# A change to a kernel

A Trainium2 kernel in raw Bass. Each change is traced through the code before it is run; then its result is given, and at the end why.

## The kernel

This version passes the check below.

~~~python
from contextlib import ExitStack
import numpy as np
import concourse.bass as bass
from concourse import mybir
ACT = mybir.ActivationFunctionType
ALU = mybir.AluOpType
F32 = mybir.dt.float32
F32R = mybir.dt.float32r
I32 = mybir.dt.int32
P = 128
NUM_TABLES = 26
F = NUM_TABLES + 1
LOOKED_UP = (8, 12, 17, 19, 20, 22, 24, 26)
GATHERED = [f for f in range(1, F) if f not in LOOKED_UP]
GROUP = 4
PARTS = 2
def evenly_spaced(features, most):
    runs = []
    for f in features:
        run = runs[-1] if runs else []
        if run and len(run) < most and (len(run) == 1 or f - run[-1] == run[-1] - run[-2]):
            run.append(f)
        else:
            runs.append([f])
    return runs
GROUPS = evenly_spaced(GATHERED, GROUP)
NG = len(GROUPS)
NL = len(LOOKED_UP)
SET = NL // 2
assert NL % 4 == 0
PLACES = []
for k in range(2):
    n, copies = SET * k, []
    for run in evenly_spaced(LOOKED_UP[SET * k:SET * (k + 1)], SET):
        copies.append((n, run))
        n += len(run)
    PLACES.append(copies)
NPLACES = sum(len(copies) for copies in PLACES)
QUAD = 32
NQUAD = P // QUAD
HALVES = 2
PER_QUAD = P // HALVES // NQUAD
PAIR = 2 * P
WIDE = 2 * PAIR
SLOTS = 4
RUNS = 3
RUN = -(-WIDE // RUNS)
assert RUNS * RUN == WIDE + 1
CHUNKS = 3
TRIPLES = []
ZROWS = 0
for t in range(0, F - 1, CHUNKS):
    TRIPLES.append((t, t + 1, ZROWS, F - 1 - t))
    ZROWS += F - 1 - t
assert ZROWS <= P
LAST_PACKS = {"sp": [x for n, x in enumerate(TRIPLES) if n % 3 < 2],
              "pool": [x for n, x in enumerate(TRIPLES) if n % 3 == 2]}
def tower(nc, bottomT, ids, ids_looked, tables, W1, b1, W2, b2, W3, out):
    B = bottomT.shape[1]
    TILES = B // P
    NPAIR_TILES = B // PAIR
    NWIDE = B // WIDE
    assert B % WIDE == 0
    H1, H2 = W1.shape[1], W2.shape[1]
    M1, M2 = H1 // P, H2 // P
    chunk_rows = [ZROWS] * CHUNKS + [P]
    NPAIRS = F * (F - 1) // 2
    V = tables[LOOKED_UP[0] - 1].shape[0]
    VCHUNKS = -(-V // P)
    VROWS = V // VCHUNKS
    assert VROWS * VCHUNKS == V and all(tables[f - 1].shape[0] == V for f in LOOKED_UP)
    HALF_CHUNKS = VCHUNKS // 2
    SMALL_SLOTS = F * PAIR // (VCHUNKS * P)
    STAGED_ROWS = VCHUNKS * P // WIDE
    assert VCHUNKS % 2 == 0 and STAGED_ROWS * WIDE == VCHUNKS * P
    assert NL - STAGED_ROWS * (NL - SMALL_SLOTS) > 1
    PACKED = 16 * len(TRIPLES)
    with ExitStack() as ctx:
        def sb(name, shape, dt=F32):
            return ctx.enter_context(nc.sbuf_tensor(name, shape, dt))
        def sem(name):
            return ctx.enter_context(nc.semaphore(name))
        identity = sb("identity", [P, P])
        ids_all = sb("ids_all", [P, TILES, NUM_TABLES], I32)
        ids_now = sb("ids_now", [P, SLOTS, NUM_TABLES], I32)
        rows = [sb(f"rows{p}", [P, len(GATHERED), P]) for p in range(2)]
        embT = sb("embT", [P, PAIR, F])
        row_number_i = sb("row_number_i", [P, VCHUNKS], I32)
        row_number = sb("row_number", [P, VCHUNKS])
        ids_wide = sb("ids_wide", [P, SET, RUNS, RUN + 1], I32)
        onehot = [sb(f"onehot{b}", [P, HALF_CHUNKS, WIDE + 1], F32R) for b in range(2)]
        parts = sb("parts", [P, NL, PARTS, VCHUNKS, P], F32R)
        staged = sb("staged", [P, NL, WIDE])
        bottom = [sb(f"bottom{b}", [P, PAIR]) for b in range(2)]
        gram = sb("gram", [P, F, PAIR])
        in_gram = gram[0:VROWS].rearrange("p f s -> p (f s)")[:, 0:SMALL_SLOTS * VCHUNKS * P].rearrange(
            "p (n c d) -> p n c d", n=SMALL_SLOTS, c=VCHUNKS)
        def small(n):
            if n < SMALL_SLOTS:
                return in_gram[:, n]
            a = NL - STAGED_ROWS * (NL - n)
            return staged[0:VROWS, a:a + STAGED_ROWS, :].rearrange("p n (c d) -> p (n c) d", d=P)
        z = sb("z", [P, CHUNKS, PAIR])
        w1 = sb("w1", [P, CHUNKS + 1, H1])
        w2 = sb("w2", [P, M1, H2])
        w3 = sb("w3", [P, M2])
        bias1 = sb("bias1", [P, M1])
        bias2 = sb("bias2", [P, M2])
        h1 = sb("h1", [P, M1, PAIR])
        h2 = sb("h2", [P, M2, PAIR])
        y = sb("y", [1, PAIR])
        turned = [ctx.enter_context(nc.psum_tensor(f"turned{b}", [P, GROUP, P], F32)) for b in range(2)]
        gram_ps = [ctx.enter_context(nc.psum_tensor(f"gram_ps{h}", [P, PER_QUAD, F], F32)) for h in range(HALVES)]
        looked_ps = [ctx.enter_context(nc.psum_tensor(f"looked_ps{b}", [P, WIDE], F32)) for b in range(2)]
        mlp_ps = [ctx.enter_context(nc.psum_tensor(f"mlp_ps{b}", [P, 512], F32)) for b in range(2)]
        y_ps = mlp_ps[0][0:1, 0:PAIR]
        ids_loaded = sem("ids_loaded")
        bottom_loaded = sem("bottom_loaded")
        weights_loaded = sem("weights_loaded")
        identity_zero = sem("identity_zero")
        identity_ready = sem("identity_ready")
        first_ids_loaded = sem("first_ids_loaded")
        ids_staged = sem("ids_staged")
        tile_begun = sem("tile_begun")
        gathered = [[sem(f"gathered{p}_{g}") for g in range(NG)] for p in range(2)]
        group_turned = sem("group_turned")
        group_placed = sem("group_placed")
        bottom_placed = sem("bottom_placed")
        wide_loaded = [sem(f"wide_loaded{k}") for k in range(SET)]
        numbers_made = sem("numbers_made")
        numbers_ready = sem("numbers_ready")
        small_loaded = [sem(f"small_loaded{n}") for n in range(NL)]
        high_cast = sem("high_cast")
        low_cast = sem("low_cast")
        onehot_built = sem("onehot_built")
        looked_up = sem("looked_up")
        looked_staged = sem("looked_staged")
        lookup_placed = sem("lookup_placed")
        w1_zero = sem("w1_zero")
        gram_done = sem("gram_done")
        gram_moved = sem("gram_moved")
        last_moved = sem("last_moved")
        last_packed = {q: sem(f"last_packed_{q}") for q in LAST_PACKS}
        z_packed = sem("z_packed")
        h1_done = sem("h1_done")
        h1_ready = sem("h1_ready")
        h2_done = sem("h2_done")
        h2_ready = sem("h2_ready")
        y_done = sem("y_done")
        y_ready = sem("y_ready")
        y_stored = sem("y_stored")
        WEIGHT_LOADS = F - 1 + 1 + 4
        LAST = NPAIR_TILES - 1
        FIRST_BY_ACT = range(2)
        LATER_BY_ACT = range(2 + SET, NL)
        AHEAD = 2
        def halves_of(k):
            return [(n, half) for n in range(SET * k, SET * (k + 1)) for half in range(2)]
        def first_turns(n):
            p, slot = n // SET, n % SET
            return [(p, g) for g in range(NG) if 1 + g * (SET - 1) // NG == slot]
        block = ctx.enter_context(nc.Block())
        def move_gram_half(engine, copy, moved, i, p, h, quads):
            engine.wait_ge(gram_done, HALVES * (2 * i + p) + h + 1)
            for c in quads:
                s = P * p + (h * NQUAD + c) * PER_QUAD
                ins = copy(gram[0:F, :, s:s + PER_QUAD],
                           gram_ps[h][QUAD * c:QUAD * c + F, :, :].rearrange("f s g -> f g s"))
            ins.then_inc(moved, 1)
        def place_group(engine, copy, i, p, g):
            features = GROUPS[g]
            n = len(features)
            step = features[1] - features[0] if n > 1 else 1
            engine.wait_ge(group_turned, NG * (2 * i + p) + g + 1)
            copy(embT[:, P * p:P * p + P, features[0]:features[-1] + 1:step],
                 turned[(NG * p + g) % 2][:, 0:n, :].rearrange("p f s -> p s f")).then_inc(group_placed, 1)
        def pack_last(engine, queue):
            engine.wait_ge(h1_done, M1 * LAST)
            engine.wait_ge(last_moved, 2 * HALVES)
            for f, g, row, n in LAST_PACKS[queue]:
                engine.dma_start(z[row:row + n, :, P:PAIR], gram[g:g + n, f:f + CHUNKS, P:PAIR]
                                 ).then_inc(last_packed[queue], 16)
        def load_small(engine, n):
            engine.dma_start(small(n), tables[LOOKED_UP[n] - 1].rearrange("(p c) d -> p c d", p=VROWS)).then_inc(small_loaded[n], 16)
        @block.sync
        def _(sp):
            def load_wide(q, n, first=False):
                if not (first and n < SET):
                    sp.wait_ge(onehot_built, 2 * (NL * q + n - SET + 1))
                sp.dma_start(ids_wide[:, n % SET, :, 0:RUN],
                             ids_looked[0:1, bass.ds(RUNS * RUN * (NL * q + n), RUNS * RUN)]
                             .to_broadcast([P, RUNS * RUN]).rearrange("p (r c) -> p r c", r=RUNS)
                             ).then_inc(wide_loaded[n % SET], 16)
            def load_bottom(i, b):
                sp.dma_start(bottom[b][:], bottomT[:, bass.ds(PAIR * i, PAIR)]).then_inc(bottom_loaded, 16)
            sp.dma_start(ids_now[:], ids[0:SLOTS * P, :].rearrange("(t p) f -> p t f", p=P)
                         ).then_inc(first_ids_loaded, 16)
            for n in range(SET):
                load_wide(0, n, True)
                load_small(sp, len(FIRST_BY_ACT) + n)
            sp.dma_start(ids_all[:], ids.rearrange("(t p) f -> p t f", p=P)).then_inc(ids_loaded, 16)
            for b in range(2):
                load_bottom(b, b)
            for n in range(SET, NL):
                load_wide(0, n, True)
            sp.wait_ge(w1_zero, 1)
            w1_row = 0
            for f in range(F - 1):
                first_f, first_g, row, n = TRIPLES[f // CHUNKS]
                row += f + 1 - first_g
                n = F - 1 - f
                sp.dma_start(w1[row:row + n, f - first_f, :], W1[w1_row:w1_row + n, :]).then_inc(weights_loaded, 16)
                w1_row += n
            sp.dma_start(w1[:, CHUNKS, :], W1[NPAIRS:NPAIRS + P, :]).then_inc(weights_loaded, 16)
            for n in range(SET):
                load_wide(1, n)
            def pack(j, moved, at=0, width=PAIR, b=None, first=False):
                if not first:
                    sp.wait_ge(h1_done, M1 * j)
                    if b is not None:
                        load_bottom(j + 1, b)
                sp.wait_ge(gram_moved, HALVES * moved)
                for f, g, row, n in TRIPLES:
                    sp.dma_start(z[row:row + n, :, at:at + width],
                                 gram[g:g + n, f:f + CHUNKS, at:at + width]).then_inc(z_packed, 16)
            pack(0, 2, first=True)
            for n in range(SET, NL):
                load_wide(1, n)
            with sp.Fori(2, NWIDE) as q:
                for k in range(2):
                    j = 2 * q - 3 + k
                    pack(j, 2 * j + 2, b=k)
                    for n in range(SET * k, SET * (k + 1)):
                        load_wide(q, n)
            for j in range(LAST - 2, LAST):
                pack(j, 2 * j + 2, b=(j + 1) % 2)
            pack(LAST, TILES - 1, 0, P)
            pack_last(sp, "sp")
        @block.gpsimd
        def _(pool):
            pool.memset(identity[:], 0.0).then_inc(identity_zero, 1)
            pool.wait_ge(identity_zero, 1)
            pool.affine_select(out=identity[:], in_=identity[:], compare_op=ALU.not_equal, fill=1.0, base=0,
                               pattern=[[-1, P]], channel_multiplier=1).then_inc(identity_ready, 1)
            pool.iota(row_number_i[:], pattern=[[1, VCHUNKS]], base=0, channel_multiplier=VCHUNKS).then_inc(numbers_made, 1)
            pool.memset(w1[:, 0:CHUNKS, :], 0.0).then_inc(w1_zero, 1)
            def gather(i, p, slot, first=False):
                if first:
                    pool.wait_ge(first_ids_loaded, 16)
                else:
                    pool.wait_ge(group_turned, NG * (2 * i + p - 1))
                pool.sem_inc(tile_begun, 1)
                for g, features in enumerate(GROUPS):
                    for f in features:
                        pool.indirect_dma_start(
                            rows[p][:, GATHERED.index(f), :], None, tables[f - 1],
                            bass.IndirectOffsetOnAxis(ap=ids_now[:, slot, f - 1:f], axis=0),
                        ).then_inc(gathered[p][g], 16)
            for p in range(2):
                gather(0, p, p, True)
            for p in range(2):
                gather(1, p, 2 + p)
            with pool.Fori(1, NPAIR_TILES // 2) as d:
                for e in range(2):
                    for p in range(2):
                        i = 2 * d + e
                        pool.wait_ge(ids_staged, 2 * i + p - SLOTS + 1)
                        gather(i, p, 2 * e + p)
            pack_last(pool, "pool")
        @block.tensor
        def _(pe):
            def look_up(q, n, half, first=False):
                if first and half == 0:
                    pe.wait_ge(low_cast, n + 1)
                pe.wait_ge(onehot_built, 2 * (NL * q + n) + half + 1)
                if half == 0 and not (first and n < 2):
                    pe.wait_ge(looked_staged, NL * q + n - 1)
                for c in range(HALF_CHUNKS):
                    for part in range(PARTS):
                        mm = pe.matmul(looked_ps[n % 2][:], parts[0:VROWS, n, part, HALF_CHUNKS * half + c, :],
                                       onehot[half][0:VROWS, c, 0:WIDE], start=(half == 0 and c == 0 and part == 0),
                                       stop=(half == 1 and c == HALF_CHUNKS - 1 and part == PARTS - 1))
                mm.then_inc(looked_up, 1)
            def turn(i, p, g, first=False):
                b = (NG * p + g) % 2
                pe.wait_ge(gathered[p][g], 16 * len(GROUPS[g]) * (i + 1))
                if not (first and NG * p + g < 2):
                    pe.wait_ge(group_placed, NG * (2 * i + p) + g - 1)
                for k, f in enumerate(GROUPS[g]):
                    mm = pe.transpose(turned[b][:, k, :], rows[p][:, GATHERED.index(f), :], identity[:])
                mm.then_inc(group_turned, 1)
            def grams(i, p, h, first=False):
                pe.wait_ge(group_placed, NG * (2 * i + p + 1))
                pe.wait_ge(bottom_placed, i + 1)
                pe.wait_ge(lookup_placed, NPLACES * (i + 1))
                if not first:
                    pe.wait_ge(gram_moved, HALVES * (2 * i + p - 1) + h + 1)
                for q in range(PER_QUAD):
                    for c in range(NQUAD):
                        e = embT[:, P * p + (h * NQUAD + c) * PER_QUAD + q, :]
                        mm = pe.matmul(gram_ps[h][QUAD * c:QUAD * c + F, q, :], e, e, start=True, stop=True)
                mm.then_inc(gram_done, 1)
            def look_up_phase(i, q=None, k=None):
                halves = halves_of(k) if q is not None else []
                for m in range(max(len(halves), NG)):
                    if k == 0 and m < HALVES:
                        grams(i - 1, 1, m)
                    if m < len(halves):
                        look_up(q, *halves[m])
                    if k != 0 and m < HALVES:
                        grams(i - 1, 1, m)
                    if m < NG:
                        turn(i, 0, m)
            def mlp(j, b, width=PAIR, at=0, grams_of=None, turn_of=None, first=False, last=False):
                if last:
                    for q in LAST_PACKS:
                        pe.wait_ge(last_packed[q], 16 * len(LAST_PACKS[q]))
                else:
                    pe.wait_ge(z_packed, PACKED * (j + 1))
                for m in range(M1):
                    if m == 0 and not first:
                        pe.wait_ge(y_ready, j)
                    if m >= 2:
                        pe.wait_ge(h1_ready, M1 * j + m - 1)
                    for k, n in enumerate(chunk_rows):
                        x = z[0:n, k, at:at + width] if k < CHUNKS else bottom[b][:, at:at + width]
                        mm = pe.matmul(mlp_ps[m % 2][:, 0:width], w1[0:n, k, P * m:P * m + P], x,
                                       start=(k == 0), stop=(k == CHUNKS))
                    mm.then_inc(h1_done, 1)
                    if grams_of is not None and m < HALVES:
                        grams(grams_of, 0, m)
                    if turn_of is not None:
                        turn(turn_of, 1, m)
                for m in range(M2):
                    for k in range(M1):
                        if m == 0:
                            pe.wait_ge(h1_ready, M1 * j + max(k + 1, M1 - 1))
                        mm = pe.matmul(mlp_ps[m % 2][:, 0:width], w2[:, k, P * m:P * m + P], h1[:, k, 0:width],
                                       start=(k == 0), stop=(k == M1 - 1))
                    mm.then_inc(h2_done, 1)
                    if turn_of is not None:
                        for g in range(M1 + m, NG, M2):
                            turn(turn_of, 1, g)
                for k in range(M2):
                    pe.wait_ge(h2_ready, M2 * j + k + 1)
                    mm = pe.matmul(y_ps[:, 0:width], w3[:, k:k + 1], h2[:, k, 0:width], start=(k == 0), stop=(k == M2 - 1))
                mm.then_inc(y_done, 1)
            pe.wait_ge(identity_ready, 1)
            for n in range(NL):
                for half in range(2):
                    look_up(0, n, half, True)
                for p, g in first_turns(n):
                    turn(0, p, g, True)
            for h in range(HALVES):
                grams(0, 0, h, True)
            look_up_phase(1, 1, 0)
            pe.wait_ge(weights_loaded, 16 * WEIGHT_LOADS)
            mlp(0, 0, grams_of=1, turn_of=1, first=True)
            look_up_phase(2, 1, 1)
            mlp(1, 1, grams_of=2, turn_of=2)
            with pe.Fori(2, NWIDE) as q:
                for k in range(2):
                    i = 2 * q - 1 + k
                    look_up_phase(i, q, k)
                    mlp(i - 1, k, grams_of=i, turn_of=i)
            look_up_phase(LAST)
            for h in range(HALVES):
                grams(LAST, 0, h)
            mlp(LAST - 1, 0, turn_of=LAST)
            for h in range(HALVES):
                grams(LAST, 1, h)
            mlp(LAST, 1, P, 0)
            mlp(LAST + 1, 1, P, P, last=True)
        @block.vector
        def _(dve):
            def stage_ids(t, slot):
                dve.tensor_copy(ids_now[:, slot, :], ids_all[:, bass.ds(t, 1), :].rearrange("p a f -> p (a f)")).then_inc(ids_staged, 1)
            def build_onehot(q, n, half, first=False):
                dve.wait_ge(wide_loaded[n % SET], 16 * (2 * q + n // SET + 1))
                if not (first and n == 0):
                    dve.wait_ge(looked_up, 2 * (NL * q + n) + half - 1)
                for c in range(HALF_CHUNKS):
                    k = HALF_CHUNKS * half + c
                    ins = dve.tensor_scalar(onehot[half][:, c, :], ids_wide[:, n % SET, :, 0:RUN],
                                            row_number[:, k:k + 1], None, ALU.is_equal)
                ins.then_inc(onehot_built, 1)
            def place_bottom(i, b, first=False):
                dve.wait_ge(bottom_loaded, 16 * (i + 1))
                if not first:
                    dve.wait_ge(gram_done, 2 * HALVES * i)
                dve.tensor_copy(embT[:, :, 0], bottom[b][:]).then_inc(bottom_placed, 1)
            def place(i, p, g):
                if g == 0:
                    dve.wait_ge(gram_done, HALVES * (2 * i + p - 1))
                place_group(dve, dve.tensor_copy, i, p, g)
            def cast_low(n):
                dve.wait_ge(high_cast, n + 1)
                dve.tensor_tensor(parts[0:VROWS, n, 1], small(n), parts[0:VROWS, n, 0].bitcast(F32),
                                  ALU.subtract).then_inc(low_cast, 1)
            dve.wait_ge(numbers_made, 1)
            dve.tensor_copy(row_number[:], row_number_i[:]).then_inc(numbers_ready, 1)
            dve.wait_ge(numbers_ready, 1)
            for n in range(NL):
                build_onehot(0, n, 0, True)
                cast_low(n)
                build_onehot(0, n, 1, True)
                if n == SET:
                    place_bottom(0, 0, True)
            dve.wait_ge(ids_loaded, 16)
            dve.wait_ge(group_turned, 2 * NG)
            def turn_of_pair(i, b, q=None, k=None, stage=True):
                if stage:
                    for p in range(2):
                        stage_ids(2 * i + 2 + p, 2 * (1 - b) + p)
                halves = halves_of(k) if q is not None else []
                if k == 0:
                    for half in halves[0:AHEAD]:
                        build_onehot(q, *half)
                for m in range(max(len(halves), NG)):
                    if m + AHEAD < len(halves):
                        build_onehot(q, *halves[m + AHEAD])
                    if m < NG:
                        place(i, 0, m)
                place_bottom(i, b)
                for g in range(NG):
                    place(i, 1, g)
                    if k == 0 and 2 <= g < 2 + AHEAD:
                        build_onehot(q, *halves_of(1)[g - 2])
            turn_of_pair(1, 1, 1, 0)
            turn_of_pair(2, 0, 1, 1)
            with dve.Fori(2, NWIDE) as q:
                for k in range(2):
                    turn_of_pair(2 * q - 1 + k, 1 - k, q, k)
            turn_of_pair(LAST, 1, stage=False)
            for h in range(HALVES):
                move_gram_half(dve, dve.tensor_copy, last_moved, LAST, 1, h, range(NQUAD // 2, NQUAD))
        @block.scalar
        def _(act):
            def stage_lookup(q, n, first=False):
                if not first:
                    act.wait_ge(lookup_placed, 2 * NPLACES * q)
                elif n >= NL - STAGED_ROWS * (NL - SMALL_SLOTS):
                    act.wait_ge(low_cast, NL - (NL - 1 - n) // STAGED_ROWS)
                act.wait_ge(looked_up, 2 * (NL * q + n + 1))
                act.copy(staged[:, n, :], looked_ps[n % 2][:]).then_inc(looked_staged, 1)
            def place_lookups(q, b, k):
                act.wait_ge(looked_staged, NL * q + SET * (k + 1))
                for n, features in PLACES[k]:
                    step = features[1] - features[0] if len(features) > 1 else 1
                    act.copy(embT[:, :, features[0]:features[-1] + 1:step],
                             staged[:, n:n + len(features), PAIR * b:PAIR * (b + 1)].rearrange("p n s -> p s n")
                             ).then_inc(lookup_placed, 1)
            def cast_high(n):
                act.wait_ge(small_loaded[n], 16)
                act.copy(parts[0:VROWS, n, 0], small(n)).then_inc(high_cast, 1)
            for n in (*FIRST_BY_ACT, *LATER_BY_ACT):
                load_small(act, n)
            for n in range(2):
                cast_high(n)
            for n in range(NL):
                if n + 2 < NL:
                    cast_high(n + 2)
                stage_lookup(0, n, True)
                for p, g in first_turns(n):
                    place_group(act, act.copy, 0, p, g)
                if n % SET == SET - 1:
                    place_lookups(0, 0, n // SET)
            act.dma_start(w2[:], W2.rearrange("(k p) n -> p k n", p=P)).then_inc(weights_loaded, 16)
            for tile, dram in ((w3, W3), (bias1, b1), (bias2, b2)):
                act.dma_start(tile[:], dram).then_inc(weights_loaded, 16)
            def move_gram(i, p, h, first=False):
                if p == 0 and h == 0 and not first:
                    act.wait_ge(z_packed, PACKED * i)
                move_gram_half(act, act.copy, gram_moved, i, p, h, range(NQUAD))
            def mlp(j, column, width=PAIR, grams_of=None, first=False):
                for m in range(M1):
                    act.wait_ge(h1_done, M1 * j + m + 1)
                    if m == 0 and not first:
                        act.wait_ge(h2_done, M2 * j)
                    act.activation(h1[:, m, 0:width], mlp_ps[m % 2][:, 0:width], ACT.Relu,
                                   bias=bias1[:, m:m + 1]).then_inc(h1_ready, 1)
                    if grams_of is not None and m < HALVES:
                        move_gram(grams_of, 0, m)
                for m in range(M2):
                    act.wait_ge(h2_done, M2 * j + m + 1)
                    if m == 0 and not first:
                        act.wait_ge(y_done, j)
                    act.activation(h2[:, m, 0:width], mlp_ps[m % 2][:, 0:width], ACT.Relu,
                                   bias=bias2[:, m:m + 1]).then_inc(h2_ready, 1)
                act.wait_ge(y_done, j + 1)
                if not first:
                    act.wait_ge(y_stored, 16 * j)
                act.copy(y[:, 0:width], y_ps[:, 0:width]).then_inc(y_ready, 1)
                act.wait_ge(y_ready, j + 1)
                act.dma_start(out[:, bass.ds(column, width)], y[:, 0:width]).then_inc(y_stored, 16)
            def look_up_phase(i, q=None, k=None):
                for h in range(HALVES):
                    move_gram(i - 1, 1, h)
                if k == 1:
                    place_lookups(q, 0, 0)
                    for n in range(SET, NL):
                        stage_lookup(q, n)
                    place_lookups(q, 0, 1)
                else:
                    for m in range(2):
                        place_lookups(q - 1 if q is not None else NWIDE - 1, 1, m)
                    if q is not None:
                        for n in range(SET):
                            stage_lookup(q, n)
            for h in range(HALVES):
                move_gram(0, 0, h, True)
            look_up_phase(1, 1, 0)
            act.wait_ge(weights_loaded, 16 * WEIGHT_LOADS)
            mlp(0, 0, grams_of=1, first=True)
            look_up_phase(2, 1, 1)
            mlp(1, PAIR, grams_of=2)
            with act.Fori(2, NWIDE) as q:
                for k in range(2):
                    i = 2 * q - 1 + k
                    look_up_phase(i, q, k)
                    mlp(i - 1, PAIR * (i - 1), grams_of=i)
            look_up_phase(LAST)
            mlp(LAST - 1, PAIR * (LAST - 1), grams_of=LAST)
            for h in range(HALVES):
                move_gram_half(act, act.copy, last_moved, LAST, 1, h, range(0, NQUAD // 2))
            mlp(LAST, B - PAIR, P)
            mlp(LAST + 1, B - P, P)
            act.wait_ge(y_stored, 16 * (LAST + 2))
def kernel(**inputs):
    import concourse.bacc as bacc
    from concourse.bass_utils import run_bass_kernel_spmd
    nc = bacc.Bacc("TRN2", target_bir_lowering=False, num_devices=1)
    arrays = {}
    def dram(name, a):
        arrays[name] = np.ascontiguousarray(a)
        return nc.dram_tensor(name, arrays[name].shape, mybir.dt.from_np(arrays[name].dtype), kind="ExternalInput").ap()
    bottomT = dram("bottomT", np.asarray(inputs["r_bottom_output"]).T)
    ids = dram("ids", inputs["ids"])
    ids_looked = dram("ids_looked", np.pad(np.asarray(inputs["ids"])[:, [f - 1 for f in LOOKED_UP]].reshape(
        -1, WIDE, NL).transpose(0, 2, 1), ((0, 0), (0, 0), (0, 1))).reshape(1, -1))
    tables = [dram(f"tbl_{n}", inputs[f"tbl_{n}"]) for n in range(NUM_TABLES)]
    W1 = dram("W1", inputs["W_top1"])
    b1 = dram("b1", np.asarray(inputs["b_top1"]).reshape(-1, P).T)
    W2 = dram("W2", inputs["W_top2"])
    b2 = dram("b2", np.asarray(inputs["b_top2"]).reshape(-1, P).T)
    W3 = dram("W3", np.asarray(inputs["W_top3"]).reshape(-1, P).T)
    B = arrays["ids"].shape[0]
    out = nc.dram_tensor("out", (1, B), F32, kind="ExternalOutput").ap()
    tower(nc, bottomT, ids, ids_looked, tables, W1, b1, W2, b2, W3, out)
    r = run_bass_kernel_spmd(nc, [arrays], core_ids=[0])
    return np.asarray(r.results[0]["out"]).reshape(B, 1)
~~~

## The check

Each version is built for the chip and then run in the instruction-level simulator with its race detector on. The run must end, and the outputs must be finite and agree with the reference within bounds. A version can fail by a data race, a semaphore race, a deadlock, NaN or inf, wrong values, a read of memory that it has not written, or a refusal by the build. The simulator fills memory that was never written with NaN and refuses most reads of bytes that still belong to an earlier tile.

## Change 1, to the kernel above

~~~diff
--- before.py
+++ after.py
@@ -10,7 +10,8 @@
 P = 128
 NUM_TABLES = 26
 F = NUM_TABLES + 1
-LOOKED_UP = (8, 12, 17, 19, 20, 22, 24, 26)
+SETS = ((2, 12, 22, 19, 20), (8, 17, 26, 24))
+LOOKED_UP = SETS[0] + SETS[1]
 GATHERED = [f for f in range(1, F) if f not in LOOKED_UP]
 GROUP = 4
 PARTS = 2
@@ -26,16 +27,16 @@
 GROUPS = evenly_spaced(GATHERED, GROUP)
 NG = len(GROUPS)
 NL = len(LOOKED_UP)
-SET = NL // 2
-assert NL % 4 == 0
+FIRST = [0, len(SETS[0]), NL]
+SET_OF = [0] * len(SETS[0]) + [1] * len(SETS[1])
 PLACES = []
 for k in range(2):
-    n, copies = SET * k, []
-    for run in evenly_spaced(LOOKED_UP[SET * k:SET * (k + 1)], SET):
+    n, copies = 0, []
+    for run in evenly_spaced(SETS[k], NL):
         copies.append((n, run))
         n += len(run)
     PLACES.append(copies)
-NPLACES = sum(len(copies) for copies in PLACES)
+NPLACES = 2
 QUAD = 32
 NQUAD = P // QUAD
 HALVES = 2
@@ -43,6 +44,8 @@
 PAIR = 2 * P
 WIDE = 2 * PAIR
 SLOTS = 4
+WIDE_SLOTS = 3
+assert NL % WIDE_SLOTS == 0
 RUNS = 3
 RUN = -(-WIDE // RUNS)
 assert RUNS * RUN == WIDE + 1
@@ -71,9 +74,7 @@
     assert VROWS * VCHUNKS == V and all(tables[f - 1].shape[0] == V for f in LOOKED_UP)
     HALF_CHUNKS = VCHUNKS // 2
     SMALL_SLOTS = F * PAIR // (VCHUNKS * P)
-    STAGED_ROWS = VCHUNKS * P // WIDE
-    assert VCHUNKS % 2 == 0 and STAGED_ROWS * WIDE == VCHUNKS * P
-    assert NL - STAGED_ROWS * (NL - SMALL_SLOTS) > 1
+    assert VCHUNKS % 2 == 0
     PACKED = 16 * len(TRIPLES)
     with ExitStack() as ctx:
         def sb(name, shape, dt=F32):
@@ -87,19 +88,16 @@
         embT = sb("embT", [P, PAIR, F])
         row_number_i = sb("row_number_i", [P, VCHUNKS], I32)
         row_number = sb("row_number", [P, VCHUNKS])
-        ids_wide = sb("ids_wide", [P, SET, RUNS, RUN + 1], I32)
+        ids_wide = sb("ids_wide", [P, WIDE_SLOTS, RUNS, RUN + 1], I32)
         onehot = [sb(f"onehot{b}", [P, HALF_CHUNKS, WIDE + 1], F32R) for b in range(2)]
         parts = sb("parts", [P, NL, PARTS, VCHUNKS, P], F32R)
-        staged = sb("staged", [P, NL, WIDE])
+        staged = [sb("staged0", [P, len(SETS[0]), WIDE]), sb("staged1", [P, len(SETS[1]), PAIR])]
         bottom = [sb(f"bottom{b}", [P, PAIR]) for b in range(2)]
         gram = sb("gram", [P, F, PAIR])
         in_gram = gram[0:VROWS].rearrange("p f s -> p (f s)")[:, 0:SMALL_SLOTS * VCHUNKS * P].rearrange(
             "p (n c d) -> p n c d", n=SMALL_SLOTS, c=VCHUNKS)
         def small(n):
-            if n < SMALL_SLOTS:
-                return in_gram[:, n]
-            a = NL - STAGED_ROWS * (NL - n)
-            return staged[0:VROWS, a:a + STAGED_ROWS, :].rearrange("p n (c d) -> p (n c) d", d=P)
+            return in_gram[:, n % SMALL_SLOTS]
         z = sb("z", [P, CHUNKS, PAIR])
         w1 = sb("w1", [P, CHUNKS + 1, H1])
         w2 = sb("w2", [P, M1, H2])
@@ -126,7 +124,7 @@
         group_turned = sem("group_turned")
         group_placed = sem("group_placed")
         bottom_placed = sem("bottom_placed")
-        wide_loaded = [sem(f"wide_loaded{k}") for k in range(SET)]
+        wide_loaded = [sem(f"wide_loaded{k}") for k in range(WIDE_SLOTS)]
         numbers_made = sem("numbers_made")
         numbers_ready = sem("numbers_ready")
         small_loaded = [sem(f"small_loaded{n}") for n in range(NL)]
@@ -151,14 +149,12 @@
         y_stored = sem("y_stored")
         WEIGHT_LOADS = F - 1 + 1 + 4
         LAST = NPAIR_TILES - 1
-        FIRST_BY_ACT = range(2)
-        LATER_BY_ACT = range(2 + SET, NL)
+        SMALL_BY_ACT = 2
         AHEAD = 2
         def halves_of(k):
-            return [(n, half) for n in range(SET * k, SET * (k + 1)) for half in range(2)]
+            return [(n, half) for n in range(FIRST[k], FIRST[k + 1]) for half in range(2)]
         def first_turns(n):
-            p, slot = n // SET, n % SET
-            return [(p, g) for g in range(NG) if 1 + g * (SET - 1) // NG == slot]
+            return [(p, g) for p in range(2) for g in range(NG) if (1, NL - 4)[p] + g // 2 == n]
         block = ctx.enter_context(nc.Block())
         def move_gram_half(engine, copy, moved, i, p, h, quads):
             engine.wait_ge(gram_done, HALVES * (2 * i + p) + h + 1)
@@ -180,29 +176,30 @@
             for f, g, row, n in LAST_PACKS[queue]:
                 engine.dma_start(z[row:row + n, :, P:PAIR], gram[g:g + n, f:f + CHUNKS, P:PAIR]
                                  ).then_inc(last_packed[queue], 16)
+        def load_wide(engine, q, n):
+            engine.dma_start(ids_wide[:, n % WIDE_SLOTS, :, 0:RUN],
+                             ids_looked[0:1, bass.ds(RUNS * RUN * (NL * q + n), RUNS * RUN)]
+                             .to_broadcast([P, RUNS * RUN]).rearrange("p (r c) -> p r c", r=RUNS)
+                             ).then_inc(wide_loaded[n % WIDE_SLOTS], 16)
         def load_small(engine, n):
             engine.dma_start(small(n), tables[LOOKED_UP[n] - 1].rearrange("(p c) d -> p c d", p=VROWS)).then_inc(small_loaded[n], 16)
         @block.sync
         def _(sp):
-            def load_wide(q, n, first=False):
-                if not (first and n < SET):
-                    sp.wait_ge(onehot_built, 2 * (NL * q + n - SET + 1))
-                sp.dma_start(ids_wide[:, n % SET, :, 0:RUN],
-                             ids_looked[0:1, bass.ds(RUNS * RUN * (NL * q + n), RUNS * RUN)]
-                             .to_broadcast([P, RUNS * RUN]).rearrange("p (r c) -> p r c", r=RUNS)
-                             ).then_inc(wide_loaded[n % SET], 16)
             def load_bottom(i, b):
                 sp.dma_start(bottom[b][:], bottomT[:, bass.ds(PAIR * i, PAIR)]).then_inc(bottom_loaded, 16)
             sp.dma_start(ids_now[:], ids[0:SLOTS * P, :].rearrange("(t p) f -> p t f", p=P)
                          ).then_inc(first_ids_loaded, 16)
-            for n in range(SET):
-                load_wide(0, n, True)
-                load_small(sp, len(FIRST_BY_ACT) + n)
+            for n in range(WIDE_SLOTS):
+                load_wide(sp, 0, n)
+                load_small(sp, SMALL_BY_ACT + n)
+            for n in range(SMALL_BY_ACT + WIDE_SLOTS, SMALL_SLOTS):
+                load_small(sp, n)
             sp.dma_start(ids_all[:], ids.rearrange("(t p) f -> p t f", p=P)).then_inc(ids_loaded, 16)
             for b in range(2):
                 load_bottom(b, b)
-            for n in range(SET, NL):
-                load_wide(0, n, True)
+            for n in range(SMALL_SLOTS, NL):
+                sp.wait_ge(low_cast, n - SMALL_SLOTS + 1)
+                load_small(sp, n)
             sp.wait_ge(w1_zero, 1)
             w1_row = 0
             for f in range(F - 1):
@@ -212,8 +209,6 @@
                 sp.dma_start(w1[row:row + n, f - first_f, :], W1[w1_row:w1_row + n, :]).then_inc(weights_loaded, 16)
                 w1_row += n
             sp.dma_start(w1[:, CHUNKS, :], W1[NPAIRS:NPAIRS + P, :]).then_inc(weights_loaded, 16)
-            for n in range(SET):
-                load_wide(1, n)
             def pack(j, moved, at=0, width=PAIR, b=None, first=False):
                 if not first:
                     sp.wait_ge(h1_done, M1 * j)
@@ -224,14 +219,10 @@
                     sp.dma_start(z[row:row + n, :, at:at + width],
                                  gram[g:g + n, f:f + CHUNKS, at:at + width]).then_inc(z_packed, 16)
             pack(0, 2, first=True)
-            for n in range(SET, NL):
-                load_wide(1, n)
             with sp.Fori(2, NWIDE) as q:
                 for k in range(2):
                     j = 2 * q - 3 + k
                     pack(j, 2 * j + 2, b=k)
-                    for n in range(SET * k, SET * (k + 1)):
-                        load_wide(q, n)
             for j in range(LAST - 2, LAST):
                 pack(j, 2 * j + 2, b=(j + 1) % 2)
             pack(LAST, TILES - 1, 0, P)
@@ -274,7 +265,7 @@
                     pe.wait_ge(low_cast, n + 1)
                 pe.wait_ge(onehot_built, 2 * (NL * q + n) + half + 1)
                 if half == 0 and not (first and n < 2):
-                    pe.wait_ge(looked_staged, NL * q + n - 1)
+                    pe.wait_ge(looked_staged, NL * q + n - (1 if n > 0 else 0))
                 for c in range(HALF_CHUNKS):
                     for part in range(PARTS):
                         mm = pe.matmul(looked_ps[n % 2][:], parts[0:VROWS, n, part, HALF_CHUNKS * half + c, :],
@@ -376,16 +367,16 @@
             def stage_ids(t, slot):
                 dve.tensor_copy(ids_now[:, slot, :], ids_all[:, bass.ds(t, 1), :].rearrange("p a f -> p (a f)")).then_inc(ids_staged, 1)
             def build_onehot(q, n, half, first=False):
-                dve.wait_ge(wide_loaded[n % SET], 16 * (2 * q + n // SET + 1))
+                dve.wait_ge(wide_loaded[n % WIDE_SLOTS], 16 * (NL // WIDE_SLOTS * q + n // WIDE_SLOTS + 1))
                 if not (first and n == 0):
                     dve.wait_ge(looked_up, 2 * (NL * q + n) + half - 1)
                 for c in range(HALF_CHUNKS):
                     k = HALF_CHUNKS * half + c
-                    ins = dve.tensor_scalar(onehot[half][:, c, :], ids_wide[:, n % SET, :, 0:RUN],
+                    ins = dve.tensor_scalar(onehot[half][:, c, :], ids_wide[:, n % WIDE_SLOTS, :, 0:RUN],
                                             row_number[:, k:k + 1], None, ALU.is_equal)
                 ins.then_inc(onehot_built, 1)
             def place_bottom(i, b, first=False):
-                dve.wait_ge(bottom_loaded, 16 * (i + 1))
+                dve.wait_ge(bottom_loaded, 16 * (2 if first else i + 1))
                 if not first:
                     dve.wait_ge(gram_done, 2 * HALVES * i)
                 dve.tensor_copy(embT[:, :, 0], bottom[b][:]).then_inc(bottom_placed, 1)
@@ -404,7 +395,7 @@
                 build_onehot(0, n, 0, True)
                 cast_low(n)
                 build_onehot(0, n, 1, True)
-                if n == SET:
+                if n == NL // 2:
                     place_bottom(0, 0, True)
             dve.wait_ge(ids_loaded, 16)
             dve.wait_ge(group_turned, 2 * NG)
@@ -436,35 +427,43 @@
                 move_gram_half(dve, dve.tensor_copy, last_moved, LAST, 1, h, range(NQUAD // 2, NQUAD))
         @block.scalar
         def _(act):
-            def stage_lookup(q, n, first=False):
+            def stage_lookup(q, n, first=False, load=None):
+                k = SET_OF[n]
                 if not first:
                     act.wait_ge(lookup_placed, 2 * NPLACES * q)
-                elif n >= NL - STAGED_ROWS * (NL - SMALL_SLOTS):
-                    act.wait_ge(low_cast, NL - (NL - 1 - n) // STAGED_ROWS)
                 act.wait_ge(looked_up, 2 * (NL * q + n + 1))
-                act.copy(staged[:, n, :], looked_ps[n % 2][:]).then_inc(looked_staged, 1)
+                if k == 0:
+                    act.copy(staged[0][:, n, :], looked_ps[n % 2][:]).then_inc(looked_staged, 1)
+                else:
+                    place = act.copy(embT[:, :, LOOKED_UP[n]], looked_ps[n % 2][:, 0:PAIR])
+                    if n == NL - 1:
+                        place.then_inc(lookup_placed, 1)
+                    act.copy(staged[1][:, n - FIRST[1], :], looked_ps[n % 2][:, PAIR:WIDE]).then_inc(looked_staged, 1)
+                if load is not None:
+                    load_wide(act, load, (n + WIDE_SLOTS) % NL)
             def place_lookups(q, b, k):
-                act.wait_ge(looked_staged, NL * q + SET * (k + 1))
+                act.wait_ge(looked_staged, NL * q + FIRST[k + 1])
                 for n, features in PLACES[k]:
                     step = features[1] - features[0] if len(features) > 1 else 1
-                    act.copy(embT[:, :, features[0]:features[-1] + 1:step],
-                             staged[:, n:n + len(features), PAIR * b:PAIR * (b + 1)].rearrange("p n s -> p s n")
-                             ).then_inc(lookup_placed, 1)
+                    at = PAIR * b if k == 0 else 0
+                    place = act.copy(embT[:, :, features[0]:features[-1] + 1:step],
+                                     staged[k][:, n:n + len(features), at:at + PAIR].rearrange("p n s -> p s n"))
+                place.then_inc(lookup_placed, 1)
             def cast_high(n):
                 act.wait_ge(small_loaded[n], 16)
                 act.copy(parts[0:VROWS, n, 0], small(n)).then_inc(high_cast, 1)
-            for n in (*FIRST_BY_ACT, *LATER_BY_ACT):
+            for n in range(SMALL_BY_ACT):
                 load_small(act, n)
             for n in range(2):
                 cast_high(n)
             for n in range(NL):
                 if n + 2 < NL:
                     cast_high(n + 2)
-                stage_lookup(0, n, True)
+                stage_lookup(0, n, True, int(n + WIDE_SLOTS >= NL))
                 for p, g in first_turns(n):
                     place_group(act, act.copy, 0, p, g)
-                if n % SET == SET - 1:
-                    place_lookups(0, 0, n // SET)
+                if n == FIRST[1] - 1:
+                    place_lookups(0, 0, 0)
             act.dma_start(w2[:], W2.rearrange("(k p) n -> p k n", p=P)).then_inc(weights_loaded, 16)
             for tile, dram in ((w3, W3), (bias1, b1), (bias2, b2)):
                 act.dma_start(tile[:], dram).then_inc(weights_loaded, 16)
@@ -498,15 +497,17 @@
                     move_gram(i - 1, 1, h)
                 if k == 1:
                     place_lookups(q, 0, 0)
-                    for n in range(SET, NL):
-                        stage_lookup(q, n)
-                    place_lookups(q, 0, 1)
+                    for n in range(FIRST[1], NL):
+                        if n + WIDE_SLOTS < NL:
+                            stage_lookup(q, n, load=q)
+                        else:
+                            stage_lookup(q, n, load=q + 1)
                 else:
                     for m in range(2):
                         place_lookups(q - 1 if q is not None else NWIDE - 1, 1, m)
                     if q is not None:
-                        for n in range(SET):
-                            stage_lookup(q, n)
+                        for n in range(FIRST[1]):
+                            stage_lookup(q, n, load=q)
             for h in range(HALVES):
                 move_gram(0, 0, h, True)
             look_up_phase(1, 1, 0)
@@ -537,7 +538,7 @@
     bottomT = dram("bottomT", np.asarray(inputs["r_bottom_output"]).T)
     ids = dram("ids", inputs["ids"])
     ids_looked = dram("ids_looked", np.pad(np.asarray(inputs["ids"])[:, [f - 1 for f in LOOKED_UP]].reshape(
-        -1, WIDE, NL).transpose(0, 2, 1), ((0, 0), (0, 0), (0, 1))).reshape(1, -1))
+        -1, WIDE, NL).transpose(0, 2, 1), ((0, 1), (0, 0), (0, 1))).reshape(1, -1))
     tables = [dram(f"tbl_{n}", inputs[f"tbl_{n}"]) for n in range(NUM_TABLES)]
     W1 = dram("W1", inputs["W_top1"])
     b1 = dram("b1", np.asarray(inputs["b_top1"]).reshape(-1, P).T)
~~~

### Trace

1. Hunks in order.
- Constants: `LOOKED_UP` becomes (2,12,22,19,20,8,17,26,24), so `NL`=9 with sets of 5 and 4. `GATHERED`, `GROUPS`, `FIRST`, `SET_OF` and `PLACES` follow; `NPLACES`=2; `WIDE_SLOTS`=3.
- Buffers: `ids_wide` has 3 slots, `staged` is split in two, `small(n)` is `in_gram[:, n % SMALL_SLOTS]`.
- Semaphores: `wide_loaded` has 3, `small_loaded` 9.
- `halves_of` and `first_turns` are redrawn.
- `load_wide` loses its wait and moves from sp to act, apart from three first loads. sp loads small tables 2 to 5, then 6 to 8 after `low_cast`.
- PE: `look_up` waits one more for n=0. DVE: `wide_loaded` counts, and `place_bottom` waits for 2 loads at first.
- act: set 1 is placed straight from PSUM into `embT`; one `lookup_placed` per set; `load_wide` after each staging.
- Host: `ids_looked` gets one more block of rows.

2. Groups. `GATHERED` is 1,3,4,5,6,7,9,10,11,13,14,15,16,18,21,23,25 (17). The runs are [1,3], [4..7], [9,10,11], [13..16], [18,21], [23,25], so `NG`=6. The `turned` banks still alternate across p. `PLACES[0]` = (0,[2,12,22]),(3,[19,20]); `PLACES[1]` = (0,[8,17,26]),(3,[24]). Slice 2:23:10 gives 2,12,22 and 8:27:9 gives 8,17,26. Every feature is written once per pair.

3. Table size. The assert needs the other looked-up tables to have as many rows as `tables[1]`, and its shape is not printed. The old asserts (`STAGED_ROWS` whole, 8 − STAGED_ROWS·(8−SMALL_SLOTS) > 1) admit `VCHUNKS` 4 or 8. The old staging in `staged` is only needed at 8, which gives `SMALL_SLOTS` = 6912 // 1024 = 6. Then `range(5, 6)` and `range(6, 9)` load tables 5 and 6,7,8; act loads 0 and 1, sp 2,3,4. All nine are loaded once.

4. Space, with `VCHUNKS`=8. `parts` grows 65536→73728 (+8192); `rows` shrinks by 1024; `staged` 16384→10240+4096 (−2048); `ids_wide` 8256→6192 (−2064). Net +3056 bytes. B, H1 and H2 are not printed. The turn schedule suits M1=4, M2=2. Then: 512+416+17408+27648+64+6192+16416+73728+14336+2048+27648+3072+8192+4096+32+4096+2048+1024 = 208976, plus 104 per 128-row tile. The Trainium skill's SBUF page gives about 208 KiB usable, 212992. B=4096 gives 212304, which fits narrowly; B=8192 would give 215632 and not fit. B stays an open risk, so this sum does not decide.

5. Small slots reused: does a load into slot 0 overtake a reader of table 0? sp waits `low_cast, n - SMALL_SLOTS + 1`: 1, 2, 3 for n=6,7,8. `cast_low(n)` itself waits `high_cast, n + 1`, so both readers have finished. Does act block before those loads? `cast_high(6)` comes at n=4, and table 6 needs only `cast_low(0)`. `move_gram(0,...)` overwrites `gram` after act waited `looked_up` 18, and PE waited `low_cast` 9 before that. Ordered.

6. `ids_wide` slots. At start sp loads (0,0),(0,1),(0,2). act at n=0..5 loads (0,3)..(0,8); at n=6,7,8 `load` is 1 and (n+3)%9 gives 0,1,2. `0 is not None`, so the zero is not skipped. In the loop k=0 loads (q,3)..(q,7), n=5 loads (q,8), and n=6..8 load (q+1,0..2). The new load uses slot n%3, whose occupant is n. act has waited `looked_up, 2 * (NL * q + n + 1)`; PE waited `onehot_built` for both halves before those matmuls, so the DVE reads are done. The DVE wait is 16·(3q+n//3+1): (0,0) 16, (0,6) 48, (1,0) 64, and one slot has one DMA in flight. This keeps the DMA page's warning about shared semaphores.

7. Last trip: q+1=NWIDE. The last element is 513·(9·NWIDE+2)+512, inside 513·9·(NWIDE+1) because of the `((0, 1), ...)` pad. Nobody reads those three loads; only the unused slots are written.

8. Lookup PSUM. With `NL` odd, (q,0) follows (q−1,8) in bank 0. The wait is 9q for n=0, which includes staging 8. n=1 waits 9q, covering 7; n=2 waits 9q+1, covering 0; n=8 waits 9q+7, covering 6. For set 1 two act copies read the bank and the increment sits on the second; the PSUM page states that the ScalarE queue is strict FIFO. No PE write meets an act read.

9. `lookup_placed`. At start `place_lookups(0,0,0)` at n=4 gives 1 and the direct copy at n=8 gives 2; `grams(0,...)` waits 2. Pair 1 gives 3 and 4; staging for q=1 waits 2·2·1=4, satisfied already. Pair 2 gives 5 from set 0 and 6 at n=8; its grams wait 6. Generally 2(i+1). The three direct copies without increment precede the fourth in the FIFO.

10. `embT` and `staged` overwritten too early? `look_up_phase` starts with both `move_gram(i - 1, 1, h)`, whose `gram_done` waits reach 4i, so both tiles of the previous pair were consumed. `staged[0]` is rewritten after `place_lookups(q-1,1,0)`, `staged[1]` a phase later; the wait for 4q covers both. `staged[1]` holds only samples 256 to 511, and is read only with b=1 at offset 0. Its RAW is covered by `looked_staged` 9q+9.

11. Cycle search. k=0 has 10 halves: DVE builds half m+2 at step m and needs half m done; PE runs half m before turn m and needs built m and placed m−2. (q,3), at DVE step 4, needs act's staging of 0, ready after PE's step 1. The ahead builds (5,0),(5,1) need load (q,5), after staging 2, in the same act phase. In k=1, (8,0) at DVE step 4 needs load (q,8), after staging 5; act gets there after `grams(i-1,1,1)` and half (5,1), both PE step 1. PE half (7,0) needs staging 5 as well. No act step here waits on a later DVE step. No cycle.

12. Startup turns: p=0 at n=1,2,3 and p=1 at n=5,6,7, two groups each, all 12 once. Turn 2 at n=2 waits `group_placed` 1, placed by act at n=1. The first `place_bottom` waits 32, met by two loads issued before sp's new waits; pair 1 also needs 32. Later bottom loads keep their waits.

13. Operands. `act.copy(embT[:, :, LOOKED_UP[n]], looked_ps[n % 2][:, 0:PAIR])` reads fp32 PSUM and writes strided SBUF, which the PSUM page allows to ScalarE. DMA from act is HWDGE without cast.

14. No ordering or value fault was found. The riskiest new access is the reload of an `ids_wide` slot from act, closed by the `looked_up` wait in `stage_lookup`. What remains is the build: the unseen length of `tables[1]` and the space sum with unseen B. The buffers were trimmed in a way that fits B=4096. The forecast is a pass.

Verdict before the run: it passes the check (chance of passing: 82 in 100).

### Result

The version failed with a semaphore race.

~~~text
SemaphoreRace: The program ends on core 0 but no engine of the core is ordered after these semaphore increments. Wait for each on core 0 before the program ends (a plain Pool drain also waits for Pool's own DMAs):
  semaphore $123 wide_loaded0: Activation (I-4808) (incremented it to 208)
  semaphore $124 wide_loaded1: Activation (I-4821) (incremented it to 208)
  semaphore $125 wide_loaded2: Activation (I-4836) (incremented it to 208)
~~~

## Trying a fix

The message says that the program ends with no engine ordered after Activation's increments that bring `wide_loaded0`, `wide_loaded1` and `wide_loaded2` to 208. Each slot gets three loads per q, and `stage_lookup(q, n, load=q + 1)` adds one for q+1=NWIDE. So 208 = 16·(3·NWIDE + 1) gives NWIDE=4, and the thirteenth load of each slot is the one named. The last DVE wait, for (3,6), (3,7) and (3,8), is 16·(3·3 + 2 + 1) = 192. Step 7 notes that nobody reads these loads, but not that nobody waits for them. A repair has to order an engine after all three. The loop's q is a runtime value, so dropping the loads could mean peeling the last trip; waiting on the issuing engine at its end is smaller. The other prefetches are waited for by DVE.

~~~diff
--- before.py
+++ after.py
@@ -528,4 +528,6 @@
             mlp(LAST + 1, B - P, P)
             act.wait_ge(y_stored, 16 * (LAST + 2))
+            for k in range(WIDE_SLOTS):
+                act.wait_ge(wide_loaded[k], 16 * (NL // WIDE_SLOTS * NWIDE + 1))
 def kernel(**inputs):
     import concourse.bacc as bacc
~~~

With NWIDE=4 each new wait asks for 16·(3·4 + 1) = 208, exactly the final value of its semaphore, so Activation is ordered after the last load and cannot wait for ever. The loads are issued long before on the same engine and depend on nothing later. No buffer grows. The message lists only these three increments. What remains is a wrong value or another fault behind this end-of-program report, and the trace's ordering steps make that unlikely. Chance of passing: 93 in 100.

The patched version passed the check.

The run confirms that the three waits end the report and that no second fault stood behind it; the patched version was not run on a chip. They cure the fault: the program now ends only after the surplus loads have landed. No overlap inside the loop is given up, since the waits follow the `y_stored` wait. The three useless loads remain; a peeled last trip would remove them and the added pad.

## Why change 1 failed

The deciding rule comes from the message: before the program ends, some engine of the core must be ordered after each DMA's semaphore increment. The final `y_stored` wait on act does not supply that order for the loads, because the Trainium skill's DMA page says that completion is not FIFO per issuing engine. Before change 1, sp loaded only blocks up to NWIDE−1, and DVE waited for all of them. On a chip the landed bytes are read by nobody, so they cannot alter this run's outputs.

The trace in hindsight. Step 7 went wrong. It reached the three surplus loads and closed them with "Nobody reads those three loads; only the unused slots are written." It tested bounds and data, and took for granted that an unread load needs no wait. Step 6 listed DVE's waits only up to (1,0) and did not run the last trip, where the largest count waited for is 48·NWIDE while the increments reach 48·NWIDE+16.

Step 14 then named the slot reload as the riskiest access, which is ordered, and left the completion increments out.

Step 4 left B open. With the NWIDE that the message gives, B=2048, and its formula totals 208976+104·16=210640 bytes, under 212992, still on its assumed M1 and M2. The passing run shows that the patched version builds; the byte total itself was not printed.

To carry over. When a prefetch runs one trip past the loop, compare each DMA semaphore's final total with the largest value any engine waits for; a load whose data is never read still needs some engine ordered after its completion before the program ends, by a wait or, for Pool's own DMAs, by a plain Pool drain.
